# A change to a kernel

A Trainium2 kernel in raw Bass. Each change is traced through the code before it is run; then its result is given, and at the end why.

## The inputs

From the reference program:

~~~python
kernel_name = 'mk_perceiver_d1_seqx_r2_6fbb17'
~~~

The reference program's inputs, by name, type and shape:

~~~text
x: float32 [4, 128, 512]
ctx_1024: float32 [4, 2048, 512]
L0_xattn_w_proj: float32 [512, 512]
L0_xattn_b_proj: float32 [512]
L0_attn_norm_w: float32 [512]
L0_attn_W_in: float32 [512, 192]
L0_attn_b_in: float32 [192]
L0_attn_W_x: float32 [64, 64]
L0_attn_b_x: float32 [64]
L0_attn_W_dt: float32 [64, 64]
L0_attn_b_dt: float32 [64]
L0_attn_W_out: float32 [64, 512]
L0_attn_b_out: float32 [512]
L0_ffn_gate_w: float32 [8, 512]
L0_ffn_gate_bias: float32 [8]
L0_ffn_w1: float32 [8, 512, 512]
L0_ffn_w3: float32 [8, 512, 512]
L0_ffn_w2: float32 [8, 512, 512]
L0_ffn_sw1: float32 [1024, 512]
L0_ffn_sw3: float32 [1024, 512]
L0_ffn_sw2: float32 [512, 1024]
~~~

## The kernel

This version passes the check below. Parts that the changes do not touch are left out, as marked.

~~~python
import concourse.bass as bass
from concourse import mybir
import numpy as np
F32 = mybir.dt.float32
I32 = mybir.dt.int32
F16 = mybir.dt.float16
U32 = mybir.dt.uint32
ALU = mybir.AluOpType
ACT = mybir.ActivationFunctionType
AX = mybir.AxisListType
P = 128
B = 4
D = 512
C = D // P
S = 2048
J = S // P
HD = 32
HG = P // HD
G = B * C
T = B * P
ST = 64
E = 8
K_TOP = 2
HS = J // 2
MB = HG * HG
KS = 3 * HD
KM = KS + 2
SC = float(HD) ** -0.5
EPS = 1e-5
WS = 16.0
NB = K_TOP * T // P + E - 1
NV = NB - E
STAGES = ([("shared", 0, it) for it in range(C)] + [("shared", 1, 0)] + [("block", k, 0) for k in range(NB)]
          + [("shared", 1, it) for it in range(1, C)])
FRONT = C + 1
STAGE_OF = {(kind, a, it): n for n, (kind, a, it) in enumerate(STAGES)}
def stage_of_block(k):
    return STAGE_OF["block", k, 0]
def seq_of_block(k):
    return 1 if k == 0 else k + 2
def seq_of_stage(n):
    kind, a, _ = STAGES[n]
    return seq_of_block(a) if kind == "block" else 2 * a
def home_of(q):
    return {0: 0, 1: 1, 2: 2}.get(q, (q - 1) % 2)
def splits_at(n):
    kind, k, it = STAGES[n]
    if kind == "shared":
        return {1: [(1, 0)], 2: [(1, 1), (2, 0)], 3: [(2, 1), (1, 2), (2, 2)], 4: [(3, 0)]}.get(n, [])
    return ([(seq_of_block(k + 1), m) for m in (1, 2) if k < NB - 1]
            + [(seq_of_block(k + 2), 0) for _ in range(1) if k + 2 < NB])
def build_program(nc, t, out):
    sb = nc.alloc_sbuf_tensor
    scoped = []
    def temp(name, shape, dt):
        h = nc.sbuf_tensor(name, shape, dt)
        scoped.append(h)
        return h.__enter__()
    x = sb("x_tok", [P, B, D], F32)
    xn = sb("xn", [P, B, D], F32)
    big = sb("ao_wproj", [P, 2 * B, D], F32)
    ao = big[:, 0:B, :].rearrange("p b (c n) -> p (b c) n", c=C)
    wproj = big[:, B:2 * B, :]
    yg = big
    xr = wproj.bitcast(F16)
    win = sb("win", [P, C, 4 * ST], F32)
    normw = sb("normw", [P, C], F32)
    biases = sb("biases", [P, 2, D], F32)
    bproj, bout, zero = biases[:, 0, :], biases[:, 1, :], biases[:, 0, :]
    wx = sb("wx", [P, 2 * ST], F32)
    wout = sb("wout", [P, D], F32)
    cols = sb("cols", [P, 4], F32)
    eps = sb("eps", [P, 2], F32)
    gwt = sb("gwt", [P, C, E], F32)
    gbias = sb("gbias", [P, B, E], F32)
# ... lines 76 to 81 left out
    idh = sb("idh", [P, P], F16)
# ... lines 83 to 85 left out
    lnv = sb("lnv", [P, 4, B], F32)
# ... lines 87 to 91 left out
    r1 = sb("r1", [P, 3, B], F32)
# ... lines 93 to 103 left out
    kh = temp("kh", [P, 2, HG, S // 4], F16)
    kl = temp("kl", [P, 2, HG, S // 4], F16)
    kstk = temp("kstk", [KM, 2, HG, HG, S // 4], F16)
    third = wst[0:KM, 1, :, :, :].rearrange("p m c n -> p (m c n)").bitcast(F16)[:, 0:HG * S]
    stacks = [kstk[:, 0, :, :, :], kstk[:, 1, :, :, :],
              third.rearrange("p (q a s) -> p q a s", q=HG, a=HG)]
# ... lines 110 to 113 left out
    q1 = temp("q1", [KS, 2, HG, P], F16)
# ... lines 115 to 149 left out
    xs_rows = nc.dram_tensor("xs_rows", (NB * P, 2 * D), F16, kind="Internal").ap()
    ys_rows = nc.dram_tensor("ys_rows", (NB * P, D), F32, kind="Internal").ap()
    xg, ye = x[:, 0:3, :].bitcast(F16), xn[:, 0:2, :]
    sil = win[:, :, :].rearrange("p (h c) n -> p h (c n)", h=2)
    bank = nc.alloc_psum_tensor("bank", [P, 8, 512], F32)
    def half_bank(n):
        return bank[:, n, :].bitcast(F16)
    sem = nc.alloc_semaphore
    consts = sem("consts_loaded")
    x_in = sem("x_loaded")
# ... lines 160 to 162 left out
    kt_in = [sem("kt_loaded_0"), sem("kt_loaded_1")]
    v_in = [sem("v_loaded_0"), sem("v_loaded_1")]
    k_rep = [[sem(f"k_stacked_{q}_{h}") for h in range(2)] for q in range(3)]
    split_hi = sem("split_hi")
    split_lo = sem("split_lo")
    lo_dve = sem("split_lo_by_vector")
# ... lines 169 to 171 left out
    ln1_var = sem("ln1_var")
    roots = sem("roots")
    xn_done = sem("xn_done")
    xb_done = sem("x_plus_b_proj")
    win_done = sem("win_scaled")
    xs_hi = sem("queries_high")
    xs_lo = sem("queries_low")
    qT_ready = sem("queries_transposed")
    q1_done = sem("queries_copied")
    sh_ready = sem("shifted_transposed")
    q2_done = sem("shifted_copied")
    m_ready = sem("max_ring_filled")
    m_taken = sem("max_ring_taken")
    mx_step = sem("max_step")
    st_done = sem("scores_ready")
# ... lines 187 to 254 left out
    MAXIMA = (range(4, 8), range(8, 12), range(12, MB), range(0, 4))
    def block_of(k):
        h, k = divmod(k, 2 * HG)
        return k // 2, 2 * h + k % 2
    def queries_of(j):
        q = xn[:, :, :].rearrange("p b (c n) -> p (b c) n", c=C)[:, j, :].rearrange("p (a d) -> p a d", a=HG)
        return q, xs[:, j % 2, :, :]
    def maxima_in(i, p):
        j = i + 1 + p // 3
        return [(j, k) for k in MAXIMA[p] if j < G]
    def scores_in(i, p):
        return [n for n in (HS * i + 2 * p + 2, HS * i + 2 * p + 3) if n < HS * G]
    CONSTS = [(wproj[:, :, :], "wproj"), (win[:, :, :], "win"), (normw[:, :], "normw"), (bproj[:, :], "bproj"),
# ... lines 268 to 270 left out
    blk = block.__enter__()
    def stack_rows(eng, j, h, src, rows):
        for row in rows:
            for q in (2 * h, 2 * h + 1):
                eng.dma_start(stacks[j % 3][row:row + HD, q, :, :],
                              src[q * HD:(q + 1) * HD, j % 2, :, :]).then_inc(k_rep[j % 3][h], 16)
    @blk.sync
    def _(sp):
        def load_k(j):
            if j >= 2:
                sp.wait_ge(split_lo, j - 1)
                sp.wait_ge(lo_dve, 2 * min(j // 2, 2))
            sp.dma_start(kt[:, j % 2, :, :], t["keysT"][j]).then_inc(kt_in[j % 2], 16)
        def load_v(j):
            if j >= 2:
                sp.wait_ge(pv_done, HS * (j - 1))
            sp.dma_start(v[:, j % 2, :, :], t["vals"][j]).then_inc(v_in[j % 2], 16)
        def copies(j, h, src, rows):
            stack_rows(sp, j, h, src, rows)
        def stack(j, h):
            sp.wait_ge(split_hi, 2 * j + 2)
            if j >= 3:
                sp.wait_ge(st_done, HS * (j - 3) + HS // 2 * (h + 1))
            copies(j, h, kh, (0, 2 * HD))
            sp.wait_ge(split_lo, j + 1)
            if j == 2:
                sp.wait_ge(lo_dve, 4)
            copies(j, h, kl, (HD,))
        sp.dma_start(x[:, 0, :], t["x"][:, 0, :]).then_inc(x0_in, 16)
        load_k(0)
        sp.dma_start(idh[:, :], t["idh"]).then_inc(id_in, 16)
        sp.dma_start(kstk[KS:KM, :, :, :, :].rearrange("k b q a s -> k (b q a s)"),
                     t["ones"].rearrange("k b a s -> k (b a s)")).then_inc(ones_in, 16)
        sp.dma_start(third[KS:KM, :], t["ones"][:, 0, :, :].rearrange("k a s -> k (a s)")).then_inc(ones_in, 16)
        sp.wait_ge(kt_in[0], 16)
        sp.dma_start(x[:, 1:B, :], t["x"][:, 1:B, :]).then_inc(x_in, 16)
        sp.wait_ge(split_hi, 2)
        copies(0, 0, kh, (0, 2 * HD))
        sp.wait_ge(lo_dve, 2)
        sp.wait_ge(split_lo, 1)
        copies(0, 0, kl, (HD,))
        copies(0, 1, kl, (HD,))
        load_k(1)
        load_v(0)
        stack(1, 0)
        load_k(2)
        stack(1, 1)
        load_k(3)
        load_v(1)
        stack(2, 0)
        stack(2, 1)
        for i in range(G):
            if i + 4 < G:
                load_k(i + 4)
            if 0 < i < G - 1:
                load_v(i + 1)
            if i + 3 < G:
                stack(i + 3, 0)
# ... lines 329 to 332 left out
            if i == G - 2:
                for m in range(3):
                    sp.dma_start(wst[:, 0, m, :, :], t["ffw"][0, m]).then_inc(w_in[0][m], 16)
        sp.wait_ge(st_done, HS * (G - 1))
        for m in range(3):
            sp.dma_start(wst[:, 1, m, :, :], t["ffw"][2, m]).then_inc(w_in[1][m], 16)
        sp.wait_ge(zero_set, 1)
        for k in range(NB):
            sp.dma_start(xs_rows[k * P:(k + 1) * P, :], zero[:, :].bitcast(F16)).then_inc(xs_zero, 16)
        def load_w(q, m, expert):
            sp.wait_ge(w_lo[m], q - 1)
            sp.dma_start(wst[:, q % 2, m, :, :], t["ffw"][expert, m]).then_inc(w_in[q % 2][m], 16)
# ... lines 345 to 354 left out
        def expert_of(k):
            return 2 + k if k < E else over[k - E] + 2
# ... lines 357 to 365 left out
    NC = 16 * len(CONSTS)
    @blk.scalar
    def _(act):
        def split_keys(j, h):
            heads = slice(h * HG // 2, (h + 1) * HG // 2)
            if h == 0:
                act.wait_ge(kt_in[j % 2], 16 * (j // 2 + 1))
                if j >= 2:
                    for half in range(2):
                        act.wait_ge(k_rep[(j - 2) % 3][half], 16 * 6 * ((j - 2) // 3 + 1))
            act.activation(kh[:, j % 2, heads, :].rearrange("p a s -> p (a s)"),
                           kt[:, j % 2, heads, :].rearrange("p a s -> p (a s)"), ACT.Copy).then_inc(split_hi, 1)
        def root(ready, count, b0, b1):
            act.wait_ge(ready, count)
            act.activation(lnv[:, 0, b0:b1], mv[:, b0:b1, 1], ACT.Sqrt, bias=eps[:, 0:1]).then_inc(roots, 1)
        def take_queries(j):
            act.wait_ge(qT_ready, j + 1)
            if j >= 2:
                act.wait_ge(m_ready, MB * (j - 1))
            act.activation(q1[:, j % 2, :, :], half_bank(6 + (j + 1) % 2)[0:KS, 512:1024]
                           .rearrange("k (a t) -> k a t", a=HG), ACT.Copy).then_inc(q1_done, 1)
        def take_shifted(j):
            act.wait_ge(sh_ready, j + 1)
            if j >= 2:
                act.wait_ge(st_done, HS * (j - 1))
            act.activation(q2[:, j % 2, :, :], half_bank(6 + j % 2)[0:KM, 512:1024]
                           .rearrange("k (a t) -> k a t", a=HG), ACT.Copy).then_inc(q2_done, 1)
        def queries_high(j):
            q, z = queries_of(j)
            act.wait_ge(xn_done, j // C + 1)
            if j >= 2:
                act.wait_ge(sh_ready, j - 1)
            act.activation(z[:, :, 0:2 * HD].rearrange("p a (r d) -> p a r d", r=2),
                           q.unsqueeze(2).broadcast_to([P, HG, 2, HD]), ACT.Copy).then_inc(xs_hi, 1)
        def exponent(n):
            act.wait_ge(st_done, n + 1)
            if n >= 4:
                act.wait_ge(pv_done, n - 3)
                act.wait_ge(add_done, n - 3)
            act.activation(pt[:, n % 4, :, :, :].rearrange("p j a t -> p (j a t)"),
                           bank[:, 2 * (n % 2):2 * (n % 2) + 2, :].rearrange("p j n -> p (j n)"),
                           ACT.Exp, scale=SC).then_inc(exp_done, 1)
        act.wait_ge(eps_set, 2)
        act.activation(r1[:, 0, 0:2], eps[:, :], ACT.Sqrt)
        for h in range(2):
            split_keys(0, h)
        root(ln1_var, 1, 0, 1)
        act.wait_ge(split_hi, 2)
        stack_rows(act, 0, 1, kh, (0, 2 * HD))
        queries_high(0)
        queries_high(1)
        take_queries(0)
        take_queries(1)
        root(ln1_var, B, 1, B)
        act.activation(r1[:, 1, 0:2], eps[:, :], ACT.Exp)
        for h in range(2):
            split_keys(1, h)
        take_shifted(0)
        exponent(0)
        exponent(1)
        queries_high(2)
        for i in range(G):
            for p in range(HS // 2):
                for n in scores_in(i, p):
                    exponent(n)
                if p == 1 and i + 2 < G:
                    take_queries(i + 2)
                if i == 0 and p < 2:
                    split_keys(2, p)
                if p in ((2, 3) if i == 0 else (0, 1)) and i + 3 < G:
                    split_keys(i + 3, p % 2)
                if p == 2 and i + 1 < G:
                    take_shifted(i + 1)
                if p == 3 and i + 3 < G:
                    queries_high(i + 3)
        def split_first(m):
            act.wait_ge(w_in[0][m], 16)
            act.activation(ws[:, 0, 0, m, :, :].rearrange("p c n -> p (c n)"),
                           wst[:, 0, m, :, :].rearrange("p c n -> p (c n)"), ACT.Copy, scale=WS).then_inc(w_hi[m], 1)
        def split_high(q, m):
            act.wait_ge(w_in[q % 2][m], 16 * (q // 2 + 1))
            if q >= 3:
                before = C - 1 if q == 3 else stage_of_block(q - 4)
                act.wait_ge((a_ready, b_ready, down_done)[m], before + 1)
            act.activation(ws[:, home_of(q), 0, m, :, :].rearrange("p c n -> p (c n)"),
                           wst[:, q % 2, m, :, :].rearrange("p c n -> p (c n)"), ACT.Copy, scale=WS)\
                .then_inc(w_hi[m], 1)
        def copy_high(b):
            act.wait_ge(h3T_ready, b + 1)
            act.activation(xh[:, :, b * P:(b + 1) * P], bank[:, b, :].rearrange("p (c n) -> p c n", c=C),
                           ACT.Copy).then_inc(xh_done, 1)
        def copy_normed(b):
            act.wait_ge(hnT_ready, b + 1)
            act.activation(hnT[:, :, b * P:(b + 1) * P], bank[:, 4 + b, :].rearrange("p (c n) -> p c n", c=C),
                           ACT.Copy).then_inc(hnT_act, 1)
        for b in range(B):
            root(ln2_var, b + 1, b, b + 1)
            act.activation(lnv[:, 1, b:b + 1], mv[:, b:b + 1, 1], ACT.Sqrt, bias=eps[:, 1:2],
                           scale=1.0 + 1e-8).then_inc(roots, 1)
            if b == 0:
                act.wait_ge(x1_done, 1)
# ... lines 467 to 469 left out
        act.wait_ge(consts, NC)
        act.activation(wo[:, 0, :], wout[:, :], ACT.Copy, scale=WS).then_inc(wo_hi, 1)
        copy_normed(B - 1)
        split_first(1)
# ... lines 474 to 489 left out
        for b in range(B):
            act.activation(xr[:, b, 0:D], xn[:, b, :], ACT.Copy).then_inc(xr_hi, 1)
        act.wait_ge(log_sub, 1)
        act.activation(lgs[:, 1, :, :], lgs[:, 0, :, :], ACT.Exp).then_inc(log_exp, 1)
        def silu(n):
            act.wait_ge(a_ready, n + 1)
            if n >= 2:
                act.wait_ge(mul_done, n - 1)
            act.activation(sil[:, n % 2, :], bank[:, 6 if n == 1 else 4, :], ACT.Silu, scale=1.0 / WS)\
                .then_inc(sil_done, 1)
        def hidden_high(n):
            act.wait_ge(mul_done, n + 1)
            if n >= 2:
                act.wait_ge(down_done, n - 1)
            act.activation(hh[:, n % 2, :], hf[:, n % 2, :], ACT.Copy).then_inc(h_hi, 1)
        def copy_out(k):
            act.wait_ge(down_done, stage_of_block(k) + 1)
            if k >= 2:
                act.wait_ge(y_st[k % 2], 16 * (k // 2))
            act.activation(ye[:, k % 2, :], bank[:, 7, :], ACT.Copy, scale=1.0 / WS).then_inc(ye_done, 1)
        for n, (kind, k, it) in enumerate(STAGES):
            todo = splits_at(n)
# ... lines 512 to 516 left out
                copy_out(STAGES[n - 1][1])
            for q, m in todo[1:]:
                split_high(q, m)
    @blk.gpsimd
    def _(pool):
        def split_keys(j, a):
            if a % 2 == 0 or j in (0, 2):
                pool.wait_ge(split_hi, 2 * j + a // 2 + 1)
            low = pool.tensor_tensor(kl[:, j % 2, a, :], kt[:, j % 2, a, :], kh[:, j % 2, a, :], ALU.subtract)
            if a == HG - 1:
                low.then_inc(split_lo, 1)
        pool.memset(eps[:, 0:1], EPS).then_inc(eps_set, 1)
        pool.memset(eps[:, 1:2], EPS * 1e-8).then_inc(eps_set, 1)
        pool.memset(ones[:, :], 1.0).then_inc(ones_set, 1)
        pool.memset(one[:, :], 1.0).then_inc(one_set, 1)
        pool.memset(trih[:, 1, :], 1.0).then_inc(one_set, 1)
        def queries_low(j):
            q, z = queries_of(j)
            pool.wait_ge(xs_hi, j + 1)
            pool.tensor_tensor(z[:, :, 2 * HD:KS], q, z[:, :, 0:HD], ALU.subtract).then_inc(xs_lo, 1)
        split_keys(0, HG - 1)
        queries_low(0)
        queries_low(1)
        for a in range(HG):
            split_keys(1, a)
        queries_low(2)
        def pair_sum(n):
            pool.wait_ge(exp_done, n + 1)
            if n >= 4:
                pool.wait_ge(den_done, n - 3)
            pool.tensor_tensor(ps2[:, n % 4, :, :], pt[:, n % 4, 0, :, :], pt[:, n % 4, 1, :, :], ALU.add)\
                .then_inc(add_done, 1)
        def add_bias():
            pool.wait_ge(xn_done, B)
            pool.wait_ge(consts, NC)
            for b in range(B):
                pool.tensor_tensor(x[:, b, :], x[:, b, :], bproj[:, :], ALU.add).then_inc(xb_done, 1)
        for i in range(G):
            for hs in range(HS):
                pair_sum(HS * i + hs)
                if i == 0 and hs == 4:
                    split_keys(2, HG - 1)
                if hs in ((5, 7) if i == 0 else (3, 5)) and i + 3 < G:
                    for a in ((0, 1) if hs == (5 if i == 0 else 3) else (2, 3)):
                        split_keys(i + 3, a)
                if hs == HS - 1 and i + 3 < G:
                    queries_low(i + 3)
        add_bias()
        pool.wait_ge(xb_done, B)
        pool.memset(zero[:, :], 0.0).then_inc(zero_set, 1)
        for b in range(B):
            pool.wait_ge(x1_done, b + 1)
# ... lines 569 to 573 left out
        for b in range(B):
            pool.wait_ge(xr_hi, b + 1)
            pool.tensor_tensor(xr[:, b, D:2 * D], xn[:, b, :], xr[:, b, 0:D], ALU.subtract).then_inc(xr_lo, 1)
        def load_x(k):
            if k >= 3:
                pool.wait_ge(xt_ready, k - 2)
            pool.dma_start(xg[:, k % 3, :], xs_rows[k * P:(k + 1) * P, :]).then_inc(xg_in[k % 3], 16)
        def store_y(k):
            pool.wait_ge(ye_done, k + 1)
            pool.dma_start(ys_rows[k * P:(k + 1) * P, :], ye[:, k % 2, :]).then_inc(y_st[k % 2], 16)
# ... lines 584 to 606 left out
    def _(dve):
        links = [0]
        def link(ins):
            links[0] += 1
            ins.then_inc(chain, 1)
            dve.wait_ge(chain, links[0])
        def stats(src, b, done):
            link(dve.bn_stats(st6[:, b, :], src[:, b, :]))
            dve.bn_aggr(mv[:, b, :], st6[:, b, :]).then_inc(done, 1)
        def take_max(j, k):
            a, q = block_of(k)
            dve.wait_ge(m_ready, MB * j + k + 1)
            dve.tensor_reduce(mx[:, a, q:q + 1], bank[:, 4 + k % 2, :], AX.X, ALU.max).then_inc(m_taken, 1)
        def shift(j):
            dve.wait_ge(m_taken, MB * (j + 1))
            z = xs[:, j % 2, :, :]
            dve.tensor_reduce(z[:, :, KS:KS + 1], mx[:, :, :], AX.X, ALU.max, negate=True).then_inc(mx_step, 1)
            dve.tensor_reduce(negm[:, :, 0:1], mx[:, :, :], AX.X, ALU.max, negate=True).then_inc(mx_step, 1)
            dve.wait_ge(mx_step, 4 * j + 1)
            dve.tensor_reduce(negm[:, :, 1:2], z[:, :, KS:KS + 1], AX.X, ALU.max, negate=True).then_inc(mx_step, 1)
            dve.wait_ge(mx_step, 4 * j + 3)
            with nc.allow_low_precision(reason="the sum of two terms is exact and rounded once"):
                dve.tensor_reduce(z[:, :, KS + 1:KM], negm[:, :, :], AX.X, ALU.add).then_inc(mx_step, 1)
        def invert(i):
            dve.wait_ge(den_done, HS * (i + 1))
            if i > 0:
                dve.wait_ge(o_free, i)
            dve.reciprocal(rden[:, :], bank[:, 6 + i % 2, P:2 * P]).then_inc(o_rd, 1)
        def divide(i):
            dve.wait_ge(o_rd, i + 1)
            dve.tensor_tensor(ao[:, i, :], bank[:, 6 + i % 2, 0:P], rden[:, :], ALU.mult).then_inc(o_free, 1)
        def first_norm(b0, b1):
            for b in range(b0, b1):
                stats(x, b, ln1_var)
        def first_normed(b):
            dve.tensor_scalar(xn[:, b, :], x[:, b, :], mv[:, b, 0:1], lnv[:, 2, b:b + 1], ALU.subtract,
                              ALU.mult).then_inc(xn_done, 1)
        dve.wait_ge(x0_in, 16)
        first_norm(0, 1)
        def low_parts(j, h):
            dve.wait_ge(split_hi, 2 * j + h + 1)
            heads = (slice(0, 2), slice(2, 3))[h]
            dve.tensor_tensor(kl[:, j % 2, heads, :], kt[:, j % 2, heads, :], kh[:, j % 2, heads, :], ALU.subtract)\
                .then_inc(lo_dve, 1)
        low_parts(0, 0)
        low_parts(0, 1)
        dve.wait_ge(roots, 1)
        link(dve.reciprocal(lnv[:, 2, 0:1], lnv[:, 0, 0:1]))
        first_normed(0)
        dve.wait_ge(xn_done, 1)
        dve.wait_ge(x_in, 16)
        first_norm(1, B)
        for k in range(0, MB, 2):
            a, q = block_of(k)
            dve.wait_ge(m_ready, k + 2)
            pair = 2 * (k // 2 % 3)
            dve.tensor_reduce(mx[:, a, q:q + 2], bank[:, pair:pair + 2, :], AX.X, ALU.max).then_inc(m_taken, 2)
        shift(0)
        for j, k in maxima_in(-1, 3):
            take_max(j, k)
        dve.wait_ge(roots, 2)
        link(dve.reciprocal(lnv[:, 2, 1:B], lnv[:, 0, 1:B]))
        def scale_win():
            dve.wait_ge(consts, NC)
            for c in range(C):
                dve.tensor_scalar(win[:, c, :], win[:, c, :], normw[:, c:c + 1], None, ALU.mult)\
                    .then_inc(win_done, 1)
        for i in range(G):
            if i == G - 1:
                scale_win()
            for p in range(HS // 2):
                for j, k in maxima_in(i, p):
                    take_max(j, k)
                if p == 0 and i > 0:
                    invert(i - 1)
                    divide(i - 1)
                if p == 1 and i in (1, 5, 9):
                    first_normed(i // C + 1)
                if p == 2 and i + 1 < G:
                    shift(i + 1)
                if p in (1, 2) and i == 0:
                    low_parts(2, p - 1)
        invert(G - 1)
        divide(G - 1)
        def split_low(q, m):
            dve.wait_ge(w_hi[m], q + 1)
            dve.scalar_tensor_tensor(ws[:, home_of(q), 1, m, :, :].rearrange("p c n -> p (c n)"),
                                     wst[:, q % 2, m, :, :].rearrange("p c n -> p (c n)"), WS,
                                     ws[:, home_of(q), 0, m, :, :].rearrange("p c n -> p (c n)"),
                                     ALU.mult, ALU.subtract).then_inc(w_lo[m], 1)
        dve.wait_ge(xb_done, B)
        for b in range(B):
# ... lines 699 to 701 left out
            stats(x1, b, ln2_var)
            dve.wait_ge(roots, 4 + 2 * b)
            link(dve.reciprocal(lnv[:, 2:4, b:b + 1], lnv[:, 0:2, b:b + 1]))
            dve.tensor_scalar(hn[:, b, :], x1[:, b, :], mv[:, b, 0:1], lnv[:, 3, b:b + 1], ALU.subtract, ALU.mult)\
# ... lines 706 to 710 left out
        link(dve.tensor_tensor_scan(upper[:, :], one[:, :], idf[:, :], 0.0, ALU.mult, ALU.add))
        dve.tensor_tensor(trih[:, 0, :], upper[:, :], idf[:, :], ALU.subtract).then_inc(tri_done, 1)
        dve.wait_ge(wo_hi, 1)
        dve.scalar_tensor_tensor(wo[:, 1, :], wout[:, :], WS, wo[:, 0, :], ALU.mult, ALU.subtract).then_inc(wo_lo, 1)
        link(dve.tensor_copy(gwh[:, :, 0:E], gwt[:, :, :]))
        dve.tensor_tensor(gwh[:, :, E:2 * E], gwt[:, :, :], gwh[:, :, 0:E], ALU.subtract).then_inc(gw_split, 1)
        split_low(0, 0)
        split_low(0, 1)
# ... lines 719 to 733 left out
        def third_norm(b):
            dve.wait_ge(roots, 11 + b)
            link(dve.reciprocal(lnv[:, 2, b:b + 1], lnv[:, 0, b:b + 1]))
            dve.tensor_scalar(xn[:, b, :], x2[:, b, :], mv[:, b, 0:1], lnv[:, 2, b:b + 1], ALU.subtract,
                              ALU.mult).then_inc(h3_done, 1)
        def split_tokens(b):
            dve.wait_ge(xh_done, b + 1)
            dve.tensor_tensor(xl[:, :, b * P:(b + 1) * P], bank[:, b, :].rearrange("p (c n) -> p c n", c=C),
                              xh[:, :, b * P:(b + 1) * P], ALU.subtract).then_inc(xl_done, 1)
        for b in range(B):
            dve.wait_ge(scan_out, b + 1)
# ... lines 745 to 758 left out
        def over_e(col):
            return r1[:, col, :].unsqueeze(2).broadcast_to([P, B, E])
        link(dve.tensor_reduce(r1[:, 0, :], lg, AX.X, ALU.max))
        dve.tensor_tensor(lgs[:, 0, :, :], lg, over_e(0), ALU.subtract).then_inc(log_sub, 1)
        def choose_experts():
            dve.wait_ge(log_exp, 1)
# ... lines 765 to 781 left out
            def per_token(row):
                return row.unsqueeze(1).broadcast_to([P, B, E])
# ... lines 784 to 800 left out
        def place_overflow():
            order = iota[:, 0:NV]
            link(dve.tensor_tensor(exb[:, :, :], ex[:, 4, :].unsqueeze(1).broadcast_to([P, NV, E]),
                                   order.unsqueeze(2).broadcast_to([P, NV, E]), ALU.is_le))
            link(dve.tensor_reduce(exo[:, :], exb[:, :, :], AX.X, ALU.add))
            dve.tensor_scalar(exi[:, :], exo[:, :], float(E - 1), None, ALU.min).then_inc(ove_ready, 1)
            for k in range(K_TOP):
                last = dve.tensor_tensor(rk[:, k, :, :], lgs[:, 2, :, :], oneh[:, k, :, :], ALU.mult)
            link(last)
            link(dve.tensor_reduce(gk[:, :, :], rk[:, 0:2, :, :], AX.X, ALU.add))
        def gated(n):
            dve.wait_ge(sil_done, n + 1)
            dve.wait_ge(b_ready, n + 1)
            dve.scalar_tensor_tensor(hf[:, n % 2, :], bank[:, 7 if n == 1 else 5, :], 1.0 / WS, sil[:, n % 2, :],
                                     ALU.mult, ALU.mult).then_inc(mul_done, 1)
        def hidden_low(n):
            dve.wait_ge(h_hi, n + 1)
            dve.tensor_tensor(hl[:, n % 2, :], hf[:, n % 2, :], hh[:, n % 2, :], ALU.subtract).then_inc(h_lo, 1)
        def slots(k):
            dve.wait_ge(xt_ready, k + 1)
            if k >= 2:
                dve.wait_ge(b_ready, stage_of_block(k - 2) + 1)
            dve.tensor_copy(xt[:, k % 2, :, :], half_bank(6).rearrange("p (c n) -> p c n", c=2 * C)).then_inc(xt_done, 1)
        choose_experts()
        def combine(b):
            dve.wait_ge(yg_in[b], 16 * K_TOP)
            link(dve.scalar_tensor_tensor(x2[:, b, :], yg[:, K_TOP * b, :], gk[:, 0, b:b + 1], x2[:, b, :], ALU.mult,
                                          ALU.add))
            link(dve.scalar_tensor_tensor(x2[:, b, :], yg[:, K_TOP * b + 1, :], gk[:, 1, b:b + 1], x2[:, b, :],
                                          ALU.mult, ALU.add))
        def finish(b):
            dve.wait_ge(y_ready, b + 1)
            dve.scalar_tensor_tensor(x1[:, b, :], bank[:, b, :], 1.0 / WS, x2[:, b, :], ALU.mult, ALU.add)\
                .then_inc(x3_done, 1)
# ... lines 835 to 858 left out
        for b in range(1, B):
            combine(b)
            finish(b - 1)
        finish(B - 1)
    @blk.tensor
    def _(pe):
        def queries(j):
            pe.wait_ge(xs_lo, j + 1)
            if j >= 3:
                pe.wait_ge(o_free, j - 2)
            for a in range(HG):
                mm = pe.transpose(half_bank(6 + (j + 1) % 2)[0:KS, 512 + a * P:512 + (a + 1) * P],
                                  xs[:, j % 2, a, 0:KS], idh[:, :])
            mm.then_inc(qT_ready, 1)
        def max_scores(j, k):
            a, q = block_of(k)
            if k == 0:
                pe.wait_ge(q1_done, j + 1)
            if k % (2 * HG) == 0:
                pe.wait_ge(k_rep[j % 3][k // (2 * HG)], 16 * 6 * (j // 3 + 1))
            if j > 0:
                pe.wait_ge(m_taken, MB * j + k - 1)
            elif k >= 6 and k % 2 == 0:
                pe.wait_ge(m_taken, k - 4)
            home = 4 + k % 2 if j > 0 else k % 6
            pe.matmul(bank[:, home, :], q1[:, j % 2, a, :], stacks[j % 3][0:KS, q, a, :],
                      start=True, stop=True).then_inc(m_ready, 1)
        def shifted(j):
            pe.wait_ge(mx_step, 4 * j + 4)
            pe.wait_ge(q1_done, min(j + 2, G))
            for a in range(HG):
                mm = pe.transpose(half_bank(6 + j % 2)[0:KM, 512 + a * P:512 + (a + 1) * P], xs[:, j % 2, a, :],
                                  idh[:, :])
            mm.then_inc(sh_ready, 1)
        def scores(n):
            i, hs = divmod(n, HS)
            if hs == 0:
                pe.wait_ge(q2_done, i + 1)
            if n >= 2:
                pe.wait_ge(exp_done, n - 1)
            for j in range(2):
                tile = 2 * hs + j
                for a in range(HG):
                    mm = pe.matmul(bank[:, 2 * (n % 2) + j, a * P:(a + 1) * P],
                                   stacks[i % 3][:, tile // 4, a, tile % 4 * P:(tile % 4 + 1) * P], q2[:, i % 2, a, :],
                                   start=True, stop=True)
            mm.then_inc(st_done, 1)
# ... lines 906 to 919 left out
        def denominators(n):
            i, hs = divmod(n, HS)
            pe.wait_ge(add_done, n + 1)
            for a in range(HG):
                mm = pe.matmul(bank[a * HD:(a + 1) * HD, 6 + i % 2, P:2 * P], ones[:, :], ps2[:, n % 4, a, :],
                               start=False, stop=(hs == HS - 1), skip_group_check=True)
            mm.then_inc(den_done, 1)
        pe.wait_ge(ones_set, 1)
        pe.wait_ge(id_in, 16)
        queries(0)
        queries(1)
        for k in range(MB):
            max_scores(0, k)
        shifted(0)
        def first_products(i, p):
            tenants = maxima_in(i, p)
            for a, n in enumerate(scores_in(i, p)):
                for j, k in tenants[a:a + 1]:
                    max_scores(j, k)
                if p == 1 and a == 1 and i + 2 < G:
                    queries(i + 2)
                scores(n)
            for j, k in tenants[2:]:
                max_scores(j, k)
        def second_products(i, p):
            done = [HS * i + 2 * p, HS * i + 2 * p + 1]
            for n in (done[0] - 2, done[1] - 2):
                if n >= 0:
                    denominators(n)
            for n in done:
                values(n)
        pe.wait_ge(ones_in, 32)
        scores(0)
        scores(1)
        for j, k in maxima_in(-1, 3):
            max_scores(j, k)
        for i in range(G):
            for p in range(3):
                first_products(i, p)
                second_products(i, p)
            if i + 1 < G:
                shifted(i + 1)
            tenants = maxima_in(i, 3)
            for j, k in tenants[0:2]:
                max_scores(j, k)
            second_products(i, 3)
            for a, n in enumerate(scores_in(i, 3)):
                scores(n)
                for j, k in tenants[2 + a:3 + a]:
                    max_scores(j, k)
        denominators(HS * G - 2)
        denominators(HS * G - 1)
        pe.wait_ge(consts, NC)
        pe.wait_ge(exp_done, HS * G)
        def project(b):
            pe.wait_ge(o_free, C * (b + 1))
            for c in range(C):
                mm = pe.matmul(bank[:, b, :], ao[:, C * b + c, :], wproj[:, c, :], start=(c == 0), stop=(c == C - 1))
            mm.then_inc(proj_done, 1)
        def transpose_normed(b):
            pe.wait_ge(hn_done, b + 1)
            for c in range(C):
                mm = pe.transpose(bank[:, 4 + b, c * P:(c + 1) * P], hn[:, b, c * P:(c + 1) * P], idf[:, :])
            mm.then_inc(hnT_ready, 1)
        def scan_in(b0, b1, n, columns, ready):
            pe.wait_ge(hnT_act, b1)
            part = slice(b0 * P, b1 * P)
            for c in range(C):
                mm = pe.matmul(bank[:, n, part], win[:, c, columns], hnT[:, c, part], start=(c == 0),
                               stop=(c == C - 1))
            mm.then_inc(ready, 1)
        UZ, GG = slice(0, 2 * ST), slice(2 * ST, 4 * ST)
# ... lines 992 to 1007 left out
        pe.wait_ge(uz_done, 1)
        pe.matmul(bank[:, 2, :], wx[ST:2 * ST, :], uz[ST:2 * ST, :], start=True, stop=True).then_inc(dt_ready, 1)
        pe.matmul(bank[:, 3, :], wx[0:ST, :], uz[0:ST, :], start=True, stop=True).then_inc(ut_ready, 1)
        scan_in(2, B, 1, GG, g_ready)
        pe.wait_ge(wo_lo, 1)
        for b in range(B):
# ... lines 1014 to 1016 left out
            mm.then_inc(scan_out, 1)
        def up(n, it, tokens=slice(0, T), last=True, parts=range(2)):
            part = slice(it * P, (it + 1) * P)
            home = home_of(seq_of_stage(n))
# ... lines 1021 to 1044 left out
        def transpose_slots(k):
            pe.wait_ge(xg_in[k % 3], 16 * (k // 3 + 1))
            pe.wait_ge(xt_done, k) if k else pe.wait_ge(mul_done, 2)
            for c in range(2 * C):
                mm = pe.transpose(half_bank(6)[:, c * P:(c + 1) * P], xg[:, k % 3, c * P:(c + 1) * P], idh[:, :])
            mm.then_inc(xt_ready, 1)
        def transpose_tokens(b):
            pe.wait_ge(h3_done, b + 1)
            for c in range(C):
                mm = pe.transpose(bank[:, b, c * P:(c + 1) * P], xn[:, b, c * P:(c + 1) * P], idf[:, :])
            mm.then_inc(h3T_ready, 1)
        FIRST, SECOND = slice(0, T // 2), slice(T // 2, T)
# ... lines 1057 to 1089 left out
        def down(n):
# ... lines 1091 to 1094 left out
            if kind == "shared":
# ... lines 1096 to 1107 left out
                return
            pe.wait_ge(ye_done, k) if k else pe.wait_ge(mul_done, 2)
            for it in range(C):
                part = slice(it * P, (it + 1) * P)
# ... lines 1112 to 1119 left out
        for n, (kind, k, it) in enumerate(STAGES):
            if n < 2:
                continue
            pe.wait_ge(mul_done, n if n > 2 else 1)
            if kind == "shared":
                up(n, it)
# ... lines 1126 to 1139 left out
def kernel(**inputs):
# ... lines 1141 to 1144 left out
    def rows(w):
        w = w.reshape(*w.shape[:-2], w.shape[-2] // P, P, w.shape[-1])
        return np.moveaxis(w, -2, -3)
    def spread(row):
        return np.broadcast_to(row, (P, *row.shape))
# ... lines 1150 to 1181 left out
    for name, arr in arrays.items():
        arr = np.ascontiguousarray(arr)
        feed[f"in_{name}"] = arr
        aps[name] = nc.dram_tensor(f"in_{name}", arr.shape, mybir.dt.from_np(arr.dtype), kind="ExternalInput").ap()
    out = nc.dram_tensor("out_0", (B, P, D), F32, kind="ExternalOutput").ap()
# ... lines 1187 to 1190 left out
~~~

## The check

Each version is built for the chip and then run in the instruction-level simulator with its race detector on. The run must end, and the outputs must be finite and agree with the reference within bounds. A version can fail by a data race, a semaphore race, a deadlock, NaN or inf, wrong values, a read of memory that it has not written, or a refusal by the build. The simulator fills memory that was never written with NaN and refuses most reads of bytes that still belong to an earlier tile. The race detector takes semaphore waits and drains, with what follows from them, as order. Queue order serves between TensorE's matmuls and transposes, except in the row-tile case below; on another engine it does not order a compute instruction's write after an earlier compute instruction's read, whatever the distance. It also counts as data races, when nothing orders them, two engines on one PSUM bank and 32-partition quadrant, reads included; two matmuls from different row tiles of one tiling mode into one bank and quadrant; and two Pool instructions in which different Q7 cores both read or both write the same 16 partitions, the cores being counted from each operand's start partition. A wait on an engine's compute instruction covers its earlier compute instructions. Most reads of SBUF or PSUM bytes last written under another tensor's name are refused, padding included.

## Change 1, to the kernel above

~~~diff
--- before.py
+++ after.py
@@ -30,6 +30,7 @@
 WS = 16.0
 NB = K_TOP * T // P + E - 1
 NV = NB - E
+ROWS = 3
 STAGES = ([("shared", 0, it) for it in range(C)] + [("shared", 1, 0)] + [("block", k, 0) for k in range(NB)]
           + [("shared", 1, it) for it in range(1, C)])
 FRONT = C + 1
@@ -63,6 +64,8 @@
     wproj = big[:, B:2 * B, :]
     yg = big
     xr = wproj.bitcast(F16)
+    wide = wproj.bitcast(F16).rearrange("p n (a z c) -> p n a z c", a=HG, z=2)
+    zw, q0 = wide[:, 0:2, :, :, :], wide[:, 2:4, :, :, :]
     win = sb("win", [P, C, 4 * ST], F32)
     normw = sb("normw", [P, C], F32)
     biases = sb("biases", [P, 2, D], F32)
@@ -176,6 +179,11 @@
     win_done = sem("win_scaled")
     xs_hi = sem("queries_high")
     xs_lo = sem("queries_low")
+    wide_hi = sem("wide_queries_high")
+    wide_lo = sem("wide_queries_low")
+    wide_lo0 = sem("wide_queries_low_by_vector")
+    wq_ready = sem("wide_queries_transposed")
+    wq_done = sem("wide_queries_copied")
     qT_ready = sem("queries_transposed")
     q1_done = sem("queries_copied")
     sh_ready = sem("shifted_transposed")
@@ -278,8 +286,9 @@
     def _(sp):
         def load_k(j):
             if j >= 2:
-                sp.wait_ge(split_lo, j - 1)
-                sp.wait_ge(lo_dve, 2 * min(j // 2, 2))
+                sp.wait_ge(lo_dve, 2 if j < 4 else 4)
+                if j > 2:
+                    sp.wait_ge(split_lo, j - 2)
             sp.dma_start(kt[:, j % 2, :, :], t["keysT"][j]).then_inc(kt_in[j % 2], 16)
         def load_v(j):
             if j >= 2:
@@ -292,31 +301,27 @@
             if j >= 3:
                 sp.wait_ge(st_done, HS * (j - 3) + HS // 2 * (h + 1))
             copies(j, h, kh, (0, 2 * HD))
-            sp.wait_ge(split_lo, j + 1)
-            if j == 2:
-                sp.wait_ge(lo_dve, 4)
+            if j > 0:
+                sp.wait_ge(split_lo, j)
+            if j in (0, 2):
+                sp.wait_ge(lo_dve, 2 if j == 0 else 4)
             copies(j, h, kl, (HD,))
         sp.dma_start(x[:, 0, :], t["x"][:, 0, :]).then_inc(x0_in, 16)
         load_k(0)
         sp.dma_start(idh[:, :], t["idh"]).then_inc(id_in, 16)
+        load_k(1)
+        stack(0, 0)
+        load_k(2)
+        load_v(0)
         sp.dma_start(kstk[KS:KM, :, :, :, :].rearrange("k b q a s -> k (b q a s)"),
                      t["ones"].rearrange("k b a s -> k (b a s)")).then_inc(ones_in, 16)
         sp.dma_start(third[KS:KM, :], t["ones"][:, 0, :, :].rearrange("k a s -> k (a s)")).then_inc(ones_in, 16)
-        sp.wait_ge(kt_in[0], 16)
-        sp.dma_start(x[:, 1:B, :], t["x"][:, 1:B, :]).then_inc(x_in, 16)
-        sp.wait_ge(split_hi, 2)
-        copies(0, 0, kh, (0, 2 * HD))
-        sp.wait_ge(lo_dve, 2)
-        sp.wait_ge(split_lo, 1)
-        copies(0, 0, kl, (HD,))
-        copies(0, 1, kl, (HD,))
-        load_k(1)
-        load_v(0)
+        stack(0, 1)
         stack(1, 0)
-        load_k(2)
         stack(1, 1)
         load_k(3)
         load_v(1)
+        sp.dma_start(x[:, 1:B, :], t["x"][:, 1:B, :]).then_inc(x_in, 16)
         stack(2, 0)
         stack(2, 1)
         for i in range(G):
@@ -373,13 +378,32 @@
                 if j >= 2:
                     for half in range(2):
                         act.wait_ge(k_rep[(j - 2) % 3][half], 16 * 6 * ((j - 2) // 3 + 1))
+                    if j - 2 < ROWS:
+                        act.wait_ge(m_ready, MB * (j - 1))
             act.activation(kh[:, j % 2, heads, :].rearrange("p a s -> p (a s)"),
                            kt[:, j % 2, heads, :].rearrange("p a s -> p (a s)"), ACT.Copy).then_inc(split_hi, 1)
         def root(ready, count, b0, b1):
             act.wait_ge(ready, count)
             act.activation(lnv[:, 0, b0:b1], mv[:, b0:b1, 1], ACT.Sqrt, bias=eps[:, 0:1]).then_inc(roots, 1)
+        def wide_high(j):
+            q, _ = queries_of(j)
+            act.wait_ge(xn_done, 1)
+            if j >= 2:
+                act.wait_ge(wq_ready, j - 1)
+            act.activation(zw[:, j % 2, :, 0, :].rearrange("p a (r d) -> p a r d", r=HG),
+                           q.unsqueeze(2).broadcast_to([P, HG, HG, HD]), ACT.Copy).then_inc(wide_hi, 1)
+        def take_wide(j):
+            if j >= 2:
+                act.wait_ge(m_ready, MB * (j - 1))
+            act.wait_ge(wq_ready, j + 1)
+            for half in range(2):
+                act.activation(q0[:, j % 2, 2 * half:2 * half + 2, :, :].rearrange("k a z t -> k (a z t)"),
+                               half_bank(6 + (j + 1) % 2)[:, 512 * half:512 * half + 512], ACT.Copy).then_inc(wq_done, 1)
         def take_queries(j):
-            act.wait_ge(qT_ready, j + 1)
+            if j < ROWS:
+                take_wide(j)
+                return
+            act.wait_ge(qT_ready, j - ROWS + 1)
             if j >= 2:
                 act.wait_ge(m_ready, MB * (j - 1))
             act.activation(q1[:, j % 2, :, :], half_bank(6 + (j + 1) % 2)[0:KS, 512:1024]
@@ -407,19 +431,19 @@
                            ACT.Exp, scale=SC).then_inc(exp_done, 1)
         act.wait_ge(eps_set, 2)
         act.activation(r1[:, 0, 0:2], eps[:, :], ACT.Sqrt)
+        root(ln1_var, 1, 0, 1)
+        wide_high(0)
         for h in range(2):
             split_keys(0, h)
-        root(ln1_var, 1, 0, 1)
-        act.wait_ge(split_hi, 2)
-        stack_rows(act, 0, 1, kh, (0, 2 * HD))
+        take_queries(0)
+        wide_high(1)
         queries_high(0)
-        queries_high(1)
-        take_queries(0)
-        take_queries(1)
-        root(ln1_var, B, 1, B)
-        act.activation(r1[:, 1, 0:2], eps[:, :], ACT.Exp)
         for h in range(2):
             split_keys(1, h)
+        queries_high(1)
+        take_queries(1)
+        wide_high(2)
+        act.activation(r1[:, 1, 0:2], eps[:, :], ACT.Exp)
         take_shifted(0)
         exponent(0)
         exponent(1)
@@ -436,7 +460,11 @@
                     split_keys(i + 3, p % 2)
                 if p == 2 and i + 1 < G:
                     take_shifted(i + 1)
-                if p == 3 and i + 3 < G:
+                if i == 1 and p == 2:
+                    root(ln1_var, B, 1, B)
+                if i == 2 and p == 0:
+                    queries_high(C)
+                if p == 3 and i + 3 < G and i != 1:
                     queries_high(i + 3)
         def split_first(m):
             act.wait_ge(w_in[0][m], 16)
@@ -520,7 +548,7 @@
     @blk.gpsimd
     def _(pool):
         def split_keys(j, a):
-            if a % 2 == 0 or j in (0, 2):
+            if a % 2 == 0 or j == 2:
                 pool.wait_ge(split_hi, 2 * j + a // 2 + 1)
             low = pool.tensor_tensor(kl[:, j % 2, a, :], kt[:, j % 2, a, :], kh[:, j % 2, a, :], ALU.subtract)
             if a == HG - 1:
@@ -534,11 +562,19 @@
             q, z = queries_of(j)
             pool.wait_ge(xs_hi, j + 1)
             pool.tensor_tensor(z[:, :, 2 * HD:KS], q, z[:, :, 0:HD], ALU.subtract).then_inc(xs_lo, 1)
-        split_keys(0, HG - 1)
+        def wide_low(j):
+            q, _ = queries_of(j)
+            pool.wait_ge(wide_hi, j + 1)
+            wide = zw[:, j % 2, :, 1, :].rearrange("p a (r d) -> p a r d", r=HG)
+            pool.tensor_tensor(wide, q.unsqueeze(2).broadcast_to([P, HG, HG, HD]),
+                               zw[:, j % 2, :, 0, :].rearrange("p a (r d) -> p a r d", r=HG), ALU.subtract)\
+                .then_inc(wide_lo, 1)
+        wide_low(1)
         queries_low(0)
-        queries_low(1)
         for a in range(HG):
             split_keys(1, a)
+        queries_low(1)
+        wide_low(2)
         queries_low(2)
         def pair_sum(n):
             pool.wait_ge(exp_done, n + 1)
@@ -559,7 +595,9 @@
                 if hs in ((5, 7) if i == 0 else (3, 5)) and i + 3 < G:
                     for a in ((0, 1) if hs == (5 if i == 0 else 3) else (2, 3)):
                         split_keys(i + 3, a)
-                if hs == HS - 1 and i + 3 < G:
+                if i == 2 and hs == 1:
+                    queries_low(C)
+                if hs == HS - 1 and i + 3 < G and i != 1:
                     queries_low(i + 3)
         add_bias()
         pool.wait_ge(xb_done, B)
@@ -645,17 +683,19 @@
         first_norm(0, 1)
         def low_parts(j, h):
             dve.wait_ge(split_hi, 2 * j + h + 1)
-            heads = (slice(0, 2), slice(2, 3))[h]
+            heads = slice(2 * h, 2 * h + 2) if j == 0 else (slice(0, 2), slice(2, 3))[h]
             dve.tensor_tensor(kl[:, j % 2, heads, :], kt[:, j % 2, heads, :], kh[:, j % 2, heads, :], ALU.subtract)\
                 .then_inc(lo_dve, 1)
-        low_parts(0, 0)
-        low_parts(0, 1)
         dve.wait_ge(roots, 1)
         link(dve.reciprocal(lnv[:, 2, 0:1], lnv[:, 0, 0:1]))
         first_normed(0)
         dve.wait_ge(xn_done, 1)
-        dve.wait_ge(x_in, 16)
-        first_norm(1, B)
+        dve.wait_ge(wide_hi, 1)
+        dve.tensor_tensor(zw[:, 0, :, 1, :].rearrange("p a (r d) -> p a r d", r=HG),
+                          queries_of(0)[0].unsqueeze(2).broadcast_to([P, HG, HG, HD]),
+                          zw[:, 0, :, 0, :].rearrange("p a (r d) -> p a r d", r=HG), ALU.subtract).then_inc(wide_lo0, 1)
+        low_parts(0, 0)
+        low_parts(0, 1)
         for k in range(0, MB, 2):
             a, q = block_of(k)
             dve.wait_ge(m_ready, k + 2)
@@ -664,8 +704,6 @@
         shift(0)
         for j, k in maxima_in(-1, 3):
             take_max(j, k)
-        dve.wait_ge(roots, 2)
-        link(dve.reciprocal(lnv[:, 2, 1:B], lnv[:, 0, 1:B]))
         def scale_win():
             dve.wait_ge(consts, NC)
             for c in range(C):
@@ -680,7 +718,14 @@
                 if p == 0 and i > 0:
                     invert(i - 1)
                     divide(i - 1)
-                if p == 1 and i in (1, 5, 9):
+                if i == 1 and p < 3:
+                    dve.wait_ge(x_in, 16)
+                    first_norm(p + 1, p + 2)
+                if i == 1 and p == 3:
+                    dve.wait_ge(roots, 2)
+                    link(dve.reciprocal(lnv[:, 2, 1:B], lnv[:, 0, 1:B]))
+                    first_normed(1)
+                if p == 1 and i in (5, 9):
                     first_normed(i // C + 1)
                 if p == 2 and i + 1 < G:
                     shift(i + 1)
@@ -862,7 +907,16 @@
         finish(B - 1)
     @blk.tensor
     def _(pe):
+        def wide_queries(j):
+            pe.wait_ge(wide_lo, j) if j else pe.wait_ge(wide_lo0, 1)
+            for n in range(2 * HG):
+                mm = pe.transpose(half_bank(6 + (j + 1) % 2)[:, n * P:(n + 1) * P], zw[:, j % 2, n // 2, n % 2, :],
+                                  idh[:, :])
+            mm.then_inc(wq_ready, 1)
         def queries(j):
+            if j < ROWS:
+                wide_queries(j)
+                return
             pe.wait_ge(xs_lo, j + 1)
             if j >= 3:
                 pe.wait_ge(o_free, j - 2)
@@ -873,19 +927,41 @@
         def max_scores(j, k):
             a, q = block_of(k)
             if k == 0:
-                pe.wait_ge(q1_done, j + 1)
+                pe.wait_ge(q1_done, j - ROWS + 1)
             if k % (2 * HG) == 0:
                 pe.wait_ge(k_rep[j % 3][k // (2 * HG)], 16 * 6 * (j // 3 + 1))
+            pe.wait_ge(m_taken, MB * j + k - 1)
+            pe.matmul(bank[:, 4 + k % 2, :], q1[:, j % 2, a, :], stacks[j % 3][0:KS, q, a, :],
+                      start=True, stop=True).then_inc(m_ready, 1)
+        def max_pair(j, k):
+            a, q = block_of(k)
+            pe.wait_ge(wq_done, 2 * j + a // 2 + 1)
+            pe.wait_ge(split_hi, 2 * j + a // 2 + 1)
             if j > 0:
-                pe.wait_ge(m_taken, MB * j + k - 1)
-            elif k >= 6 and k % 2 == 0:
+                pe.wait_ge(m_taken, MB * j + k)
+            elif k >= 6:
                 pe.wait_ge(m_taken, k - 4)
-            home = 4 + k % 2 if j > 0 else k % 6
-            pe.matmul(bank[:, home, :], q1[:, j % 2, a, :], stacks[j % 3][0:KS, q, a, :],
-                      start=True, stop=True).then_inc(m_ready, 1)
+            home = 4 if j > 0 else k % 6
+            for n, (z, keys) in enumerate(((0, kh), (1, kh), (0, kl))):
+                if n == 2 and j > 0:
+                    pe.wait_ge(split_lo, j)
+                if n == 2 and j in (0, 2):
+                    pe.wait_ge(lo_dve, j + (a // 2 + 1 if j == 0 else 2))
+                for d in range(2):
+                    lanes = slice((q + d) * HD, (q + d + 1) * HD)
+                    mm = pe.matmul(bank[:, home + d, :], q0[lanes, j % 2, a, z, :], keys[lanes, j % 2, a, :],
+                                   start=(n == 0), stop=(n == 2))
+                    if n == 2:
+                        mm.then_inc(m_ready, 1)
         def shifted(j):
             pe.wait_ge(mx_step, 4 * j + 4)
-            pe.wait_ge(q1_done, min(j + 2, G))
+            if j < ROWS:
+                pe.wait_ge(xs_lo, j + 1)
+            following = min(j + 1, G - 1)
+            if following < ROWS:
+                pe.wait_ge(wq_done, 2 * following + 2)
+            else:
+                pe.wait_ge(q1_done, following - ROWS + 1)
             for a in range(HG):
                 mm = pe.transpose(half_bank(6 + j % 2)[0:KM, 512 + a * P:512 + (a + 1) * P], xs[:, j % 2, a, :],
                                   idh[:, :])
@@ -894,6 +970,8 @@
             i, hs = divmod(n, HS)
             if hs == 0:
                 pe.wait_ge(q2_done, i + 1)
+            if i < ROWS and hs % (HS // 2) == 0:
+                pe.wait_ge(k_rep[i % 3][hs // (HS // 2)], 16 * 6 * (i // 3 + 1))
             if n >= 2:
                 pe.wait_ge(exp_done, n - 1)
             for j in range(2):
@@ -927,12 +1005,21 @@
         pe.wait_ge(ones_set, 1)
         pe.wait_ge(id_in, 16)
         queries(0)
-        queries(1)
-        for k in range(MB):
-            max_scores(0, k)
+        for k in range(0, MB, 2):
+            if k == 8:
+                queries(1)
+            max_pair(0, k)
         shifted(0)
         def first_products(i, p):
             tenants = maxima_in(i, p)
+            if tenants and tenants[0][0] < ROWS:
+                max_pair(*tenants[0])
+                for n in scores_in(i, p):
+                    scores(n)
+                if p == 1:
+                    queries(i + 2)
+                max_pair(*tenants[2])
+                return
             for a, n in enumerate(scores_in(i, p)):
                 for j, k in tenants[a:a + 1]:
                     max_scores(j, k)
@@ -951,8 +1038,8 @@
         pe.wait_ge(ones_in, 32)
         scores(0)
         scores(1)
-        for j, k in maxima_in(-1, 3):
-            max_scores(j, k)
+        for j, k in maxima_in(-1, 3)[0::2]:
+            max_pair(j, k)
         for i in range(G):
             for p in range(3):
                 first_products(i, p)
@@ -960,6 +1047,13 @@
             if i + 1 < G:
                 shifted(i + 1)
             tenants = maxima_in(i, 3)
+            if tenants and tenants[0][0] < ROWS:
+                max_pair(*tenants[0])
+                second_products(i, 3)
+                for n in scores_in(i, 3):
+                    scores(n)
+                max_pair(*tenants[2])
+                continue
             for j, k in tenants[0:2]:
                 max_scores(j, k)
             second_products(i, 3)
~~~

### Trace

1. The hunks in order.
- `ROWS = 3`. Views `zw` and `q0` are placed over `wproj` as f16 `[P,2,4,2,128]`. Five semaphores are added: `wide_hi`, `wide_lo`, `wide_lo0`, `wq_ready`, `wq_done`.
- Sync: `load_k` and `stack` waits are recounted, loads are reordered, and the `x[:,1:B]` load moves later.
- Scalar: `split_keys` gains an `m_ready` wait. `wide_high` and `take_wide` are new. The prologue is reordered, `stack_rows` leaves it, and the second `root` moves to i=1, p=2.
- Pool: `split_keys(0,3)` goes, `wide_low(1)` and `wide_low(2)` come, and `queries_low(C)` moves.
- Vector: `low_parts(0,·)` covers all heads, slot 0's low part is new, and norms 1..3 move to i=1.
- Tensor: `wide_queries` and `max_pair` serve j<3, `max_pair` in banks 0-5 and then 4-5. Waits in `shifted` and `scores` are recounted, and the product loops get a pair form.

2. Shapes. `wproj` holds 4·512 fp32, which is 4·1024 f16 per partition, and 1024 = 4·2·128. Transposed column block n = 2a+z lands at `q0[:, slot, a, z, :]`, since `take_wide` copies 512 columns (two a) per half. Each matmul takes 32 rows from `lanes`, starting at 0/32/64/96. The Trainium skill (TensorE page) allows those starts. The terms hi·kh, lo·kh, hi·kl are the same three that `q1` and `stacks` gave.

3. Do row tiles collide in a bank? The two d values use banks `home` and `home+1`, and one bank keeps one row tile through its three matmuls. Rows 64/96 start at k=8 in banks 2,3, earlier filled by k=2 from rows 0/32. k=8 waits `m_taken` 4, which says those banks were read. For j>0, `m_taken >= MB*j+k` requires every earlier block to be taken. No overlap is found here.

4. Do wide transposes hurt the accumulators in banks 6,7? They now write all 1024 f16 columns. `queries(0)` goes to bank 7 and `queries(1)` to bank 6, both before i=0. `queries(2)` goes to bank 7 during i=0, whose output uses bank 6. `shifted(1)` then waits `wq_done` 6. The bodies of `values` are partly left out, but the bank numbers keep these apart.

5. Low-part counts. Pool now gives `split_lo` 1 after j=1 and 2 after j=2; Vector gives `lo_dve` 2 after j=0 and 4 after j=2. `load_k(2)` waits `lo_dve` 2; `load_k(3)` waits `split_lo` 1; `load_k(4)` waits `lo_dve` 4 and `split_lo` 2. `max_pair(2,·)` waits `split_lo` 2 and `lo_dve` 4. All agree.

6. Prologue order. Scalar runs `wide_high(0)`, `split_keys(0,·)`, then `take_queries(0)`, which needs `wq_ready` 1, hence `wide_lo0`, which Vector gives before `low_parts`. `wide_high(1)` releases Pool's `wide_low(1)`, so `queries(1)` at k=8 can run. `wide_high(2)` waits `wq_ready` 1, which orders the reuse of zw slot 0. The prologue ends.

7. Can the new wait in `split_keys` always be met? It reads `if j - 2 < ROWS: act.wait_ge(m_ready, MB * (j - 1))`, on h=0. The trips are j=2 (16), j=3 (32), j=4 (48).
- j=2 is called at i=0, p=0. All 16 blocks of j=0 precede `shifted(0)`, so it is met.
- j=3 is called at i=0, p=2, after exponents 6 and 7. Tensor's `first_products(0,2)` runs `max_pair(1,12)`, `scores(6)` and `scores(7)` (needing `exp_done` 5 and 6), then `max_pair(1,14)`. `m_ready` reaches 32, so it is met.
- j=4 is called at i=1, p=0, because for i≠0 the pair is (0,1). The next step follows it.

8. i=1, p=0 on Scalar: `scores_in(1,0)` is 10, 11, so `exponent(10)` and `exponent(11)` bring `exp_done` to 12. Then `split_keys(4,0)` waits `m_ready >= 48`. Exponent 12 belongs to p=1, behind this wait.

Tensor in i=1, with tenants of j=2:
- k=0..3 were issued at i=0, p=3: `m_ready` 36.
- p=0: `max_pair(2,4)`, `scores(10)`, `scores(11)`, `max_pair(2,6)`: 40.
- p=1: `max_pair(2,8)`; `scores(12)` needs `exp_done` 11 and `scores(13)` needs 12, both met; `queries(3)`; `max_pair(2,10)`: 44.
- p=2: `max_pair(2,12)`: 46. Then `scores(14)` waits `exp_done >= 13`, which is `exponent(12)`.

The last pair, `max_pair(2,14)`, follows `scores(14)` and `scores(15)` in `first_products`. So `m_ready` stops at 46 while Scalar needs 48, and `exp_done` stops at 12 while Tensor needs 13.

9. Is there another source for either count? `m_ready` is incremented only in `max_pair` and `max_scores`, both on Tensor; `exp_done` is incremented only in `exponent`, on Scalar. Both streams run in program order. No printed line breaks the cycle, and it holds on any schedule.

10. Remaining places. Moved norms: Vector's `first_norm` at i=1 feeds `root` at i=1, p=2, with `roots` 2 read at p=3; the counts agree, but Scalar never gets there. The load of `wproj` over `zw`/`q0` sits in left-out Sync lines, so its place is not guessed. At i≥1 it would follow `stack(4,1)`, whose `split_hi` 10 needs `m_ready` 48. Separate `m_ready` increments for the two row tiles rest on MATMULs completing in program order, as the TensorE page states.

11. Weighing: the operands, banks and prologue counts close. The cycle of steps 8 and 9 is certain: Scalar at `split_keys(4,0)` waits for a pair that Tensor issues only after an exponent queued behind that same wait. The placing of the constants load is at most a possibility. The forecast is a hang in the second head group.

Verdict before the run: it deadlocks (chance of passing: 3 in 100).

### Result

The version deadlocked.

~~~text
DeadlockException: Deadlock detected!
simulate(): machine quiescent with 52 timeline(s) still parked — deadlock:
  core 0 I-143: parked on SemWait { wait: SyncWait { sync_type: semaphore, id: 115, ant_name: Some("split_hi"), wait_mode: sem_ge_imm, wait_value: Some(10), wait_reg: None }, receive_overhead_ns: 0 }
  core 0 I-1892: parked on SemWait { wait: SyncWait { sync_type: semaphore, id: 115, ant_name: Some("split_hi"), wait_mode: sem_ge_imm, wait_value: Some(9), wait_reg: None }, receive_overhead_ns: 35 }
  core 0 I-2606: parked on SemWait { wait: SyncWait { sync_type: semaphore, id: 137, ant_name: Some("max_ring_filled"), wait_mode: sem_ge_imm, wait_value: Some(47), wait_reg: None }, receive_overhead_ns: 7 }
[cut]
~~~

## Trying a fix

Step 8 found this cycle. `split_hi` 10 is `stack(4, 0)` on Sync, `split_hi` 9 Pool's `split_keys(4, 0)`, and `max_ring_filled` 47 Vector's `take_max(2, 14)`. The message is cut before Scalar's wait for 48. The fix places that split behind exponents 14 and 15.

~~~diff
--- before.py
+++ after.py
@@ -457,5 +457,5 @@
                 if i == 0 and p < 2:
                     split_keys(2, p)
-                if p in ((2, 3) if i == 0 else (0, 1)) and i + 3 < G:
+                if p in ((2, 3) if i + 1 < ROWS else (0, 1)) and i + 3 < G:
                     split_keys(i + 3, p % 2)
                 if p == 2 and i + 1 < G:
~~~

At i=1 the split now follows exponents 14 and 15, so `max_pair(2, 14)` can bring `m_ready` to 48. Pool, parked after `pair_sum(11)`, has given the 12 that `exponent(15)` needs; after `pair_sum(13)` it has given the 14 for `exponent(17)`. Both counts are exact, without slack. From i=2 the old order remains. The left-out constants load over `wproj` is the main risk, since a race there may have been hidden. Chance of passing: 77 in 100.

The patched version passed the check.

The pass confirms that Scalar's trip at i=1 was the fault, and that Pool's unchanged calls at hs 3 and 5 are met; the patched version was not run on a chip. It cures the cycle: the added wait stands and only its place moves. Given up is the early split of keys 4: its first half stood ahead of exponents 12 to 15 and its second ahead of exponents 14 to 17. The forecast's race over `wproj` did not show.

## Why change 1 failed

The deciding rule comes from the code: each queue issues in program order, so a wait may not stand ahead of work that its own count needs. Before the change `split_keys` waited only for loads and for the copies counted by `k_rep`, and the maxima read `stacks`, so its early place was safe. A chip would hang too (not run); the Trainium skill's page on hangs names an unsatisfiable set of semaphore waits as a cause.

The trace in hindsight. The trace's forecast was right. Step 8 decided it, and step 9 ruled out another printed source for either count.

Step 4 rested partly on the left-out body of `values`, and step 10 left the load into `wproj` open because its Sync lines are not printed. The deadlock does not settle that load. The later pass means that the check raised nothing against it, or against the banks and row tiles of steps 3 and 4, in the patched version.

To carry over. When a queue gains a wait on another engine's progress, find for each loop trip the last instruction that supplies the count, and check that neither it nor anything ahead of it on its queue needs work queued behind the new wait, directly or through other queues.
